# A change to a kernel

A Trainium2 kernel in raw Bass. Each change is traced through the code before it is run; then its result is given, and at the end why.

## The inputs

From the reference program:

~~~python
kernel_name = 'mk_hybrid_d1_jaxref_r8_d9f480'
~~~

The reference program's inputs, by name, type and shape:

~~~text
L0_attn_a_x: float32 [1, 2048, 128]
L0_attn_a_W_Q: float32 [128, 128]
L0_attn_a_W_K: float32 [128, 128]
L0_attn_a_W_V: float32 [128, 128]
L0_attn_a_W_O: float32 [128, 128]
L0_attn_b_w_qkv: float32 [384, 128]
L0_attn_b_w_out: float32 [128, 128]
L0_ffn_W_r: float32 [128, 128]
L0_ffn_W_k: float32 [128, 128]
L0_ffn_W_v: float32 [128, 128]
L0_ffn_mu_r: float32 [128]
L0_ffn_mu_k: float32 [128]
~~~

## The kernel

This version passes the check below. Parts that the changes do not touch are left out, as marked.

~~~python
from contextlib import ExitStack
import numpy as np
import concourse.bass as bass
from concourse import mybir
F32 = mybir.dt.float32
BF16 = mybir.dt.bfloat16
F32R = mybir.dt.float32r
I32 = mybir.dt.int32
ALU = mybir.AluOpType
ACT = mybir.ActivationFunctionType
AX = mybir.AxisListType
P = 128
T = 2048
D = 128
H = 16
HD = D // H
TILES = T // P
CH = 512
NCH = T // CH
TPC = CH // P
G = H // 4
PAIRS = H // 2
EPS = 1e-5
HALVES = 2
PROD_ROWS = HALVES * HALVES * HD
POS_ROWS = 4
SHIFT_ROW = PROD_ROWS + POS_ROWS
ROWS = SHIFT_ROW + HALVES
CONST_ROWS = ROWS - PROD_ROWS
SIDE = 64
BOUND = 30.0
SHIFT = -32.0
V1 = HD + 1
WARM_UP = 2
W_Q, W_K, W_V, W_O, W_R, W_KK, W_VV, W_QKV, W_OUT, MU_R, MU_K = (
    0, 128, 256, 384, 512, 640, 768, 896, 1280, 1408, 1409)
N_W = 1410
W_FIRST = W_O
C_ID, C_SAME, C_TRI, C_BLK, C_HM, C_CQ, C_SQ, C_CK, C_SK = 0, 128, 256, 384, 512, 528, 656, 784, 912
N_C = 1040
C_FIRST = C_TRI
B_ID, B_TRI = 0, 128
N_B = 256
def program(nc, x_in, w_in, c_in, cb_in, krow_in, qrow_in, out):
    with ExitStack() as ctx:
        def sb(name, shape, dt):
            return ctx.enter_context(nc.sbuf_tensor(name, shape, dt))
        def sem(name):
            return ctx.enter_context(nc.semaphore(name))
        ps = ctx.enter_context(nc.psum_tensor("ps", [P, 8, CH], F32))
        probs = sb("probs", [P, 3 * 4 * CH], F32)
# ... lines 52 to 57 left out
        cs = sb("cs", [P, N_C], F32)
        cb = sb("cb", [P, N_B], BF16)
# ... lines 60 to 68 left out
        largest = sb("largest", [1, 1], F32)
        flag = sb("flag", [1, 1], I32)
        warm = sb("warm", [P, 2], F32)
        negmax = sb("negmax", [P, H * TILES], F32)
        omu = sb("omu", [P, 2], F32)
        rden = sb("rden", [P, TILES * H], F32)
        parts_last = sb("parts_last", [P, 2, HALVES, CH], F32)
        with ExitStack() as rows:
            def row_tensor(name):
                return rows.enter_context(nc.sbuf_tensor(name, [P, PAIRS, CH], F32R))
            qr = [row_tensor(f"qr{n}") for n in range(NCH)]
            kr = [row_tensor(f"kr{n}") for n in range(NCH - 1)]
            with nc.sbuf_tensor("parts_mid", [P, 2, 2, HALVES, CH], F32) as parts_mid:
                pass
            kr.append(row_tensor(f"kr{NCH - 1}"))
        parts = [probs[:, 2 * T:3 * T].rearrange("p (s i t) -> p s i t", s=2, i=HALVES), parts_mid[:, 0], parts_mid[:, 1], parts_last]
        scr = sb("scr", [P, 16 * T], F32)
        xt_a = probs[:, 0:T]
        xh_a = probs[:, T:2 * T]
        area = [scr[:, T * i:T * (i + 1)] for i in range(13)]
        (att_t, xh, prev_r, prev_k, mix_rt, mix_k, relu_k, kact, gate_r, spare, xt_b, q_tmp, qft) = area
        k_rot, k_exp, k_relu, k_feat = gate_r, spare, relu_k, kact
# ... lines 91 to 99 left out
        kc = nc.dram_tensor("kc", [NCH, 2, CONST_ROWS, PAIRS, CH], F32, kind="Internal").ap()
        qc = nc.dram_tensor("qc", [NCH, 2, CONST_ROWS, PAIRS, CH], F32, kind="Internal").ap()
        ms = nc.dram_tensor("ms", [2, P, HALVES, P], F32, kind="Internal").ap()
        def sems(names):
            return [sem(s) for s in names.split()]
        x_loaded = [sem(f"x_loaded{n}") for n in range(NCH)]
        x_again = [sem(f"x_again{n}") for n in range(NCH)]
        rows_loaded = [sem(f"rows_loaded{n}") for n in range(NCH)]
        const_copied = [sem(f"const_copied{n}") for n in range(NCH)]
        const_loaded = [sem(f"const_loaded{n}") for n in range(NCH)]
        w_loaded, w_rest, c_loaded, c_rest, cb_loaded, stored = sems("w_loaded w_rest c_loaded c_rest cb_loaded stored")
        ln1_ready = [sem(f"ln1_ready{n}") for n in range(NCH)]
        pool_ready, dve_step = sems("pool_ready dve_step")
        ln_var, ln_rstd, ln_shift, xh_ready, xt_psum, xt_ready = (
            [sem(f"{s}{i}") for i in range(4)] for s in ("ln_var", "ln_rstd", "ln_shift", "xh_ready", "xt_psum", "xt_ready"))
        qk_psum, v_psum, hi_ready, parts_ready, v_ready = sems("qk_psum v_psum hi_ready parts_ready v_ready")
# ... lines 116 to 119 left out
        s_done, exp_done, mask_done, pv_done, ot_ready, o_turned, o_recip, o_norm = sems(
            "s_done exp_done mask_done pv_done ot_ready o_turned o_recip o_norm")
# ... lines 122 to 127 left out
        ident = cs[:, C_ID:C_ID + P]
        block = ctx.enter_context(nc.Block())
        def kbs(c):
            return TPC * (c + 1)
        def kbs_before(c):
            return sum(G * kbs(i) for i in range(c))
        def score_buffer(c, n):
            return 1 if n == 2 * kbs(c) - 1 and n % 3 == 0 else n % 3
        def back(c, n):
            b = score_buffer(c, n)
            here = [n - m for m in range(n) if score_buffer(c, m) == b]
            before = [n + 2 * kbs(i) - m for i in (c, max(c - 1, 0)) for m in range(2 * kbs(i)) if score_buffer(i, m) == b]
            return min(here or before)
        def probs_slot(i):
            if i % 4 == 1:
                return x[:, :, :].rearrange("p t d -> p (t d)").rearrange("p (h q) -> p h q", h=4)
            k = (0, 0, 1, 2)[i % 4]
            return probs[:, k * 4 * CH:(k + 1) * 4 * CH].rearrange("p (h q) -> p h q", h=4)
        def at_least(eng, s, count):
            if count > 0:
                eng.wait_ge(s, count)
        def cols(n):
            return slice(CH * n, CH * (n + 1))
        def tiles(n):
            return slice(TPC * n, TPC * (n + 1))
        def ln_apply(engine, waits, l, n, dst):
            waits.wait_ge(ln_rstd[l], n + 1)
            for j in range(TPC):
                ins = engine.tensor_scalar(dst[:, P * j:P * (j + 1)], x[:, TPC * n + j, :], negmean[:, n, j:j + 1],
                                           rstd[:, n, j:j + 1], ALU.add, ALU.mult)
            ins.then_inc(xh_ready[l] if l != LN1 else ln1_ready[n], 1)
        def each(*stages):
            for stage in stages:
                for n in range(NCH):
                    stage(n)
# ... lines 163 to 167 left out
        def but_first(stage):
            return lambda n: stage(n) if n else None
        def trail(first, second):
            for n in range(NCH + 1):
                if n < NCH:
                    first(n)
                if n:
                    second(n - 1)
        def low(n):
            return n
        def high(n):
            return 4 + n
        def key_blocks(c):
            full = [(kb, 0) for kb in range(TPC * c)]
            diagonal = [(TPC * c + j, P * j) for j in range(TPC)]
            if not full:
                return diagonal
            order = [b for pair in zip(full[:TPC - 1], diagonal) for b in pair]
            return order + diagonal[TPC - 1:] + full[TPC - 1:]
        def masked(c, i):
            return sum(kb >= TPC * c for kb, _ in key_blocks(c)[:i + 1])
        LN1, LN2, LN3, LN4 = range(4)
        ROW_LOADS = 16 * 2 * 2 * HALVES * HALVES
        CONST_LOADS = 16 * 2 * 2
        @block.sync
        def _(sp):
            xd = x_in.rearrange("(t p) d -> p t d", p=P)
            def load_x(n):
                sp.dma_start(x[:, tiles(n), :], xd[:, tiles(n), :]).then_inc(x_loaded[n], 16)
            def copy_constants(n):
                sp.dma_start(kc[n].rearrange("s r j t -> (s r) (j t)"), krow_in[n]).then_inc(const_copied[n], 16)
                sp.dma_start(qc[n].rearrange("s r j t -> (s r) (j t)"), qrow_in[n]).then_inc(const_copied[n], 16)
            def constant_rows(n):
                sp.wait_ge(const_copied[n], 32)
                for s in range(2):
                    a = SIDE * s + PROD_ROWS
                    sp.dma_start(kr[n][a:a + CONST_ROWS, :, :].bitcast(F32), kc[n, s]).then_inc(const_loaded[n], 16)
                    sp.dma_start(qr[n][a:a + CONST_ROWS, :, :].bitcast(F32), qc[n, s]).then_inc(const_loaded[n], 16)
            def product_rows(n):
                for m, (dst, order) in enumerate(((qr, (0, 0, 1, 1)), (kr, (0, 1, 0, 1)))):
                    sp.wait_ge(parts_ready, 2 * n + m + 1)
                    for r, i in enumerate(order):
                        for s in range(2):
                            a = SIDE * s + HD * r
                            sp.dma_start(dst[n][a:a + HD, :, :].bitcast(F32),
                                         parts[n][SIDE * s:SIDE * (s + 1), m, i, :]).then_inc(rows_loaded[n], 16)
            load_x(0)
            sp.dma_start(cs[:, 0:C_FIRST], c_in[:, 0:C_FIRST]).then_inc(c_loaded, 16)
            sp.dma_start(w[:, 0:W_FIRST], w_in[:, 0:W_FIRST]).then_inc(w_loaded, 16)
            load_x(1)
            copy_constants(0)
            load_x(2)
            load_x(3)
            for n in range(1, NCH):
                copy_constants(n)
            constant_rows(0)
            product_rows(0)
            sp.dma_start(cs[:, C_FIRST:N_C], c_in[:, C_FIRST:N_C]).then_inc(c_rest, 16)
            sp.dma_start(w[:, W_FIRST:N_W], w_in[:, W_FIRST:N_W]).then_inc(w_rest, 16)
            sp.dma_start(cb[:, :], cb_in.bitcast(BF16)).then_inc(cb_loaded, 16)
            for n in range(1, NCH - 1):
                product_rows(n)
                constant_rows(n)
            for n in range(1, NCH - 1):
                sp.wait_ge(rows_loaded[n], ROW_LOADS)
            product_rows(NCH - 1)
            constant_rows(NCH - 1)
            sp.wait_ge(flag_ready, 1)
            small = sp.value_load(flag[0:1, 0:1], min_val=0, max_val=1)
            with sp.If(small == 0):
                for n in range(NCH):
                    sp.wait_ge(const_loaded[n], CONST_LOADS)
                sp.wait_ge(g_parts, 2)
                sp.dma_start(ms.rearrange("a p i q -> p a (i q)"), nmp.rearrange("p a i q -> p a (i q)")).then_inc(g_stored, 16)
                sp.wait_ge(g_stored, 16)
                for s in range(2):
                    a = SIDE * s + SHIFT_ROW
                    for n in range(NCH):
                        sp.dma_start(qr[n][a:a + HALVES, :, :].bitcast(F32).rearrange("i j (b q) -> i (j b) q", q=P),
                                     ms[s, 32 * n:32 * (n + 1)].rearrange("p i q -> i p q")).then_inc(g_rows, 16)
            sp.wait_ge(pv_done, 4 + kbs_before(NCH) - 2)
            for n in range(NCH):
                sp.dma_start(x[:, tiles(n), :], xd[:, tiles(n), :]).then_inc(x_again[n], 16)
            od = out.rearrange("(t p) d -> p t d", p=P)
            for n in range(NCH):
                sp.wait_ge(f_added, NCH + n + 1)
                sp.dma_start(od[:, tiles(n), :], x[:, tiles(n), :]).then_inc(stored, 16)
            sp.wait_ge(stored, 16 * NCH)
        @block.gpsimd
        def _(pool):
            nc.gpsimd.memset(neghalf[:], -0.5).then_inc(pool_ready, 1)
            nc.gpsimd.memset(vaug[:], 1.0).then_inc(pool_ready, 1)
            pool.wait_ge(pool_ready, 1)
            def rstd_of(l, n):
                pool.wait_ge(ln_var[l], n + 1)
                nc.gpsimd.tensor_tensor(rstd[:, n], veps[:, n], neghalf[:], ALU.pow).then_inc(ln_rstd[l], 1)
            def shift_of(l, n):
                rstd_of(l, n)
                pool.wait_ge(ln_rstd[l], n + 1)
                nc.gpsimd.tensor_tensor(shift_by[:, n], negmean[:, n], rstd[:, n], ALU.mult).then_inc(ln_shift[l], 1)
            def shift(f, n):
                pool.wait_ge(xt_ready[(LN2, LN4)[f]], n + 1)
                nc.gpsimd.tensor_scalar(prev_r[:, cols(n)], xt_f[:, cols(n)], omu[:, 0:1], 0.0, ALU.mult, ALU.add).then_inc(shifted, 1)
            def turned_qk(n):
                for s, (a, b) in enumerate(((q_rot, q_tmp), (k_rot, k_tmp))):
                    pool.wait_ge((rot_parts_q, rot_parts_k)[s], n + 1)
                    nc.gpsimd.tensor_tensor(a[:, cols(n)], a[:, cols(n)], b[:, cols(n)], ALU.add).then_inc(rot_ready, 1)
            for n in range(NCH):
                rstd_of(LN1, n)
                if n % 2:
                    ln_apply(nc.gpsimd, pool, LN1, n, xh_a[:, cols(n)])
            each(lambda n: shift_of(LN2, n), lambda n: shift(0, n))
            each(lambda n: shift_of(LN3, n))
            for n in range(NCH - 1):
                turned_qk(n)
            each(lambda n: shift_of(LN4, n), lambda n: shift(1, n))
        @block.scalar
        def _(act):
            act.wait_ge(pool_ready, 1)
            nc.scalar.activation(warm[:, 0:1], neghalf[:, 0:1], ACT.Exp).then_inc(exp_done, 3)
            def turned(psum, ready, n, bank, dst):
                act.wait_ge(psum, n + 1)
                nc.scalar.copy(dst, ps[:, bank, :]).then_inc(ready, 1)
            def take_high(n, s):
                act.wait_ge(qk_psum, 2 * n + s + 1)
                nc.scalar.activation(parts[n][:, s, 0, :].bitcast(F32R), ps[:, 4 + 2 * s + n % 2, :], ACT.Copy,
                                     scale=(float(HD) ** -0.5, 1.0)[s]).then_inc(hi_ready, 1)
            def take_values(n):
                act.wait_ge(v_psum, n + 1)
                act.wait_ge(pool_ready, 2)
                nc.scalar.copy(vaug[:, tiles(n), 0:H * V1].rearrange("p t (h v) -> p t h v", h=H)[:, :, :, 0:HD],
                               ps[:, 2 + n % 2, :].rearrange("p (t h v) -> p t h v", t=TPC, h=H)).then_inc(v_ready, 1)
            def take_xt(n):
                turned(xt_psum[LN1], xt_ready[LN1], n, 0, xt_a[:, cols(n)])
            take_xt(0)
            for n in range(NCH):
                take_high(n, 0)
                if n + 1 < NCH:
                    take_xt(n + 1)
                take_high(n, 1)
                take_values(n)
            def exps(c, g):
                k0 = g * kbs(c) + kbs_before(c)
                for i, (kb, w0) in enumerate(key_blocks(c)):
                    slot = probs_slot(i)
                    for u in range(2):
                        n = 2 * i + u
                        if u == 0:
                            act.wait_ge(pv_done, k0 + (i + 1))
                        act.wait_ge(s_done, k0 * 2 + n + 1)
                        b = 2 * score_buffer(c, n)
                        nc.scalar.activation(slot[:, 2 * u:2 * u + 2, w0:CH], ps[:, b:b + 2, w0:CH],
# ... lines 320 to 323 left out
            def ln_act(l, n):
                act.wait_ge(ln_shift[l], n + 1)
                for j in range(TPC):
                    t = TPC * n + j
# ... lines 328 to 330 left out
            def load_table(f):
                nc.scalar.activation(warm[:, 0:1], neghalf[:, 0:1], f)
            def relu(f, n):
                act.wait_ge(fk_psum, NCH * f + n + 1)
                nc.scalar.activation(relu_k[:, cols(n)], ps[:, high(n), :], ACT.Relu).then_inc(relu_ready, 1)
            def gate(f, n):
                act.wait_ge(fr_psum, NCH * f + n + 1)
                nc.scalar.activation(gate_r[:, cols(n)], ps[:, low(n), :], ACT.Sigmoid).then_inc(gate_ready, 1)
            def take_v(n):
                act.wait_ge(bv_psum, n + 1)
                nc.scalar.copy(vb[:, tiles(n), 0:D], ps[:, high(n), :].rearrange("p (t d) -> p t d", t=TPC)).then_inc(bv_ready, 1)
# ... lines 342 to 346 left out
            def turned_f(f, n):
                l = (LN2, LN4)[f]
                turned(xt_psum[l], xt_ready[l], n, low(n), xt_f[:, 1 + CH * n:1 + CH * (n + 1)])
            def last_gate(n):
                gate(0, n)
                if n == NCH - 1:
                    load_table(ACT.Exp)
            def turned_att(n):
                turned(att_psum, att_ready, n, low(n), att_t[:, cols(n)])
# ... lines 356 to 370 left out
        def _(dve):
            steps = [0]
            def then(ins):
                steps[0] += 1
                ins.then_inc(dve_step, 1)
                dve.wait_ge(dve_step, steps[0])
            def ln_stats(l, n):
                for j in range(TPC):
                    steps[0] += 1
                    nc.vector.bn_stats(stats[:, n, j, :], x[:, TPC * n + j, :]).then_inc(dve_step, 1)
                for j in range(TPC):
                    dve.wait_ge(dve_step, steps[0] - TPC + 1 + j)
                    ins = nc.vector.bn_aggr(mv[:, n, j, :], stats[:, n, j, :])
                then(ins)
                nc.vector.tensor_scalar(negmean[:, n], mv[:, n, :, 0], -1.0, None, ALU.mult)
                nc.vector.tensor_scalar(veps[:, n], mv[:, n, :, 1], EPS, None, ALU.add).then_inc(ln_var[l], 1)
            def ln1_stats(n):
                dve.wait_ge(x_loaded[n], 16)
                ln_stats(LN1, n)
            def ln1_apply(n):
                if n % 2 == 0:
                    ln_apply(nc.vector, dve, LN1, n, xh_a[:, cols(n)])
            def low_half(n, s):
                dve.wait_ge(hi_ready, 2 * n + s + 1)
                nc.vector.scalar_tensor_tensor(parts[n][:, s, 1, :], ps[:, 4 + 2 * s + n % 2, :], (float(HD) ** -0.5, 1.0)[s],
                                               parts[n][:, s, 0, :], ALU.mult, ALU.subtract).then_inc(parts_ready, 1)
            def bound(step):
                if step == 0:
                    dve.wait_ge(gram_psum, 1)
                    for i in range(2):
                        ins = nc.vector.tensor_tensor(gram[:, i, :], ps[:, 1, P * i:P * (i + 1)], cs[:, C_SAME:C_SAME + P], ALU.mult)
                    ins.then_inc(gram_ready, 1)
                if step == 1:
                    dve.wait_ge(turns_psum, 1)
                    then(nc.vector.tensor_copy(gram[:, 2, :], ps[:, 1, 0:P]))
                    then(nc.vector.tensor_tensor(gram[:, 2, :], ps[:, 1, P:2 * P], gram[:, 2, :], ALU.mult))
                    nc.vector.tensor_reduce(fourth[:, :], gram[:, 2, :], AX.X, ALU.add).then_inc(fourth_ready, 1)
                if step == 2:
                    dve.wait_ge(bound_psum, 1)
                    then(nc.vector.tensor_reduce(largest[:, :], ps[0:1, 1, 0:P], AX.X, ALU.max))
                    nc.vector.tensor_scalar(flag[0:1, 0:1], largest[:, :], (BOUND * float(HD) ** 0.5 / D) ** 4, None,
                                            ALU.is_le).then_inc(flag_ready, 1)
            nc.vector.memset(ot[:], 1.0).then_inc(ot_ready, 1)
            nc.vector.memset(o_inv[:], 1.0).then_inc(o_norm, 1)
            ln1_stats(0)
            ln1_stats(1)
            ln1_apply(0)
            for n in range(NCH):
                low_half(n, 0)
                low_half(n, 1)
                if n + 2 < NCH:
                    ln1_stats(n + 2)
                    ln1_apply(n + 2)
                if n < 3:
                    bound(n)
            dve.wait_ge(w_rest, 16)
            nc.vector.tensor_scalar(omu[:, :], w[:, MU_R:MU_K + 1], -1.0, 1.0, ALU.mult, ALU.add)
            dve.wait_ge(flag_ready, 1)
            small = dve.value_load(flag[0:1, 0:1], min_val=0, max_val=1)
            with dve.If(small == 0):
                nc.vector.memset(warm[:, 1:2], 0.0).then_inc(g_max, 2)
                for qb in range(TILES):
                    for h in range(H):
                        dve.wait_ge(g_scores, H * qb + h + 1)
                        column = P * (h % 2) + 32 * (qb // TPC) + TPC * (h // 2) + qb % TPC
                        nc.vector.tensor_reduce(negmax[:, column:column + 1],
                                                ps[:, 4 * (h % 2):4 * (h % 2) + 4, :].rearrange("p b n -> p (b n)")[:, 0:(qb + 1) * P],
                                                AX.X, ALU.max, negate=True).then_inc(g_max, 1)
                for a in range(2):
                    dve.wait_ge(g_turned, a + 1)
# ... lines 441 to 443 left out
                    dve.wait_ge(g_step, 2 * a + 2)
                    nc.vector.tensor_tensor(nmp[:, a, 1, :], nmt[:, a, :], nmp[:, a, 0, :], ALU.subtract).then_inc(g_parts, 1)
            def normalize(c, g):
                dve.wait_ge(o_turned, G * c + g + 1)
                sums = ps[:, 7, :].rearrange("p (a r) -> p a r", r=32)
                nc.vector.reciprocal(o_inv[:], sums[:, :, HD]).then_inc(o_recip, 1)
                dve.wait_ge(o_recip, G * c + g + 1)
                a = P * (G * c + g)
                nc.vector.tensor_tensor(att[:, a:a + P].rearrange("p (a v) -> p a v", v=HD), sums[:, :, 0:HD],
                                        o_inv[:].unsqueeze(2).broadcast_to([P, 4 * TPC, HD]), ALU.mult).then_inc(o_norm, 1)
            def group(c, g):
                k0 = g * kbs(c) + kbs_before(c)
                for i, (kb, w0) in enumerate(key_blocks(c)):
                    if kb < TPC * c:
                        continue
                    slot = probs_slot(i)[:, :, w0:w0 + P]
                    dve.wait_ge(exp_done, k0 * 2 + (3 + 2 * (i + 1)))
                    nc.vector.tensor_tensor(slot, slot, cs[:, C_TRI:C_TRI + P].unsqueeze(1).broadcast_to([P, 4, P]),
                                            ALU.min).then_inc(mask_done, 1)
                    if masked(c, i) == 3:
                        normalize(c, g)
                dve.wait_ge(pv_done, k0 + (4 + kbs(c)))
                nc.vector.tensor_copy(ot[:], ps[:, 6, :]).then_inc(ot_ready, 1)
            dve.wait_ge(c_rest, 16)
            for c in range(NCH):
                for g in range(G):
                    group(c, g)
            nc.vector.memset(vb[:, :, D:D + 1], 1.0)
            nc.vector.memset(xt_f[:, 0:1], 0.0)
            nc.vector.tensor_scalar(w_mu[:, 0], w[:, W_KK:W_KK + D], w[:, MU_K:MU_K + 1], None, ALU.mult)
            nc.vector.tensor_scalar(w_mu[:, 1], w[:, W_KK:W_KK + D], omu[:, 1:2], None, ALU.mult).then_inc(mu_ready, 1)
            normalize(NCH, 0)
            def add_y(n):
                dve.wait_ge(x_again[n], 16)
                dve.wait_ge(y_psum, n + 1)
                nc.vector.tensor_tensor(x[:, tiles(n), :], ps[:, high(n), :].rearrange("p (t d) -> p t d", t=TPC), x[:, tiles(n), :],
                                        ALU.add).then_inc(y_added, 1)
                dve.wait_ge(y_added, n + 1)
                ln_stats(LN2, n)
            def mix_r(f, n):
                dve.wait_ge(shifted, NCH * f + n + 1)
                nc.vector.scalar_tensor_tensor(mix_rt[:, cols(n)], xt_f[:, 1 + CH * n:1 + CH * (n + 1)], w[:, MU_R:MU_R + 1],
                                               prev_r[:, cols(n)], ALU.mult, ALU.add).then_inc(mixed, 1)
            def k_squared(f, n):
                dve.wait_ge(relu_ready, NCH * f + n + 1)
                nc.vector.scalar_tensor_tensor(kact[:, cols(n)], ps[:, high(n), :], 0.0, relu_k[:, cols(n)],
                                               ALU.max, ALU.mult).then_inc(kact_ready, 1)
            def add_mix(f, n, l):
                dve.wait_ge(gate_ready, NCH * f + n + 1)
                dve.wait_ge(fv_psum, NCH * f + n + 1)
                then(nc.vector.tensor_tensor(gate_r[:, cols(n)], ps[:, high(n), :], gate_r[:, cols(n)], ALU.mult))
                nc.vector.tensor_tensor(x[:, tiles(n), :], x[:, tiles(n), :], gate_r[:, cols(n)].rearrange("p (t d) -> p t d", t=TPC),
                                        ALU.add).then_inc(f_added, 1)
                if l is not None:
                    dve.wait_ge(f_added, NCH * f + n + 1)
# ... lines 499 to 539 left out
            def add_y2(n):
                dve.wait_ge(y2_psum, n + 1)
                nc.vector.tensor_tensor(x[:, tiles(n), :], ps[:, high(n), :].rearrange("p (t d) -> p t d", t=TPC), x[:, tiles(n), :],
                                        ALU.add).then_inc(y2_added, 1)
                dve.wait_ge(y2_added, n + 1)
                ln_stats(LN4, n)
# ... lines 546 to 549 left out
        def _(pe):
            def turn(src, bank, done):
                for j in range(TPC):
                    ins = nc.tensor.transpose(ps[:, bank, P * j:P * (j + 1)], src[:, P * j:P * (j + 1)], ident)
                ins.then_inc(done, 1)
            def natural(bank, src, c0):
                for j in range(TPC):
                    ins = nc.tensor.matmul(ps[:, bank, P * j:P * (j + 1)], src[:, P * j:P * (j + 1)], w[:, c0:c0 + D],
                                           start=True, stop=True)
                return ins
            def turn_ln1(n):
                pe.wait_ge(ln1_ready[n], 1)
                at_least(pe, xt_ready[LN1], n)
                turn(xh_a[:, cols(n)], 0, xt_psum[LN1])
            def query_or_key(n, s):
                pe.wait_ge(xt_ready[LN1], n + 1)
                if n >= 2:
                    pe.wait_ge(parts_ready, 2 * (n - 2) + s + 1)
                nc.tensor.matmul(ps[:, 4 + 2 * s + n % 2, :], w[:, (W_Q, W_K)[s]:(W_Q, W_K)[s] + D], xt_a[:, cols(n)],
                                 start=True, stop=True).then_inc(qk_psum, 1)
            def values(n):
                at_least(pe, v_ready, n - 1)
                natural(2 + n % 2, xt_a[:, cols(n)], W_V).then_inc(v_psum, 1)
            def gram_products():
                for i, c0 in enumerate((W_Q, W_K)):
                    ins = nc.tensor.matmul(ps[:, 1, P * i:P * (i + 1)], w[:, c0:c0 + D], w[:, c0:c0 + D], start=True, stop=True)
                ins.then_inc(gram_psum, 1)
            def fourth_powers():
                pe.wait_ge(gram_ready, 1)
                for i in range(2):
                    ins = nc.tensor.matmul(ps[:, 1, P * i:P * (i + 1)], gram[:, i, :], gram[:, 1 - i, :], start=True, stop=True)
                ins.then_inc(turns_psum, 1)
            def sum_of_heads():
                pe.wait_ge(fourth_ready, 1)
                nc.tensor.matmul(ps[0:1, 1, 0:P], fourth[:, :], cs[:, C_SAME:C_SAME + P], start=True, stop=True).then_inc(bound_psum, 1)
            pe.wait_ge(c_loaded, 16)
            nc.tensor.transpose(ps[:, 7, 0:P], ident, ident).then_inc(pv_done, 4)
            pe.wait_ge(w_loaded, 16)
            gram_products()
            for _ in range(WARM_UP):
                nc.tensor.matmul(ps[:, 7, 0:W_FIRST], ident, w[:, 0:W_FIRST], start=True, stop=True)
            def wait_rows(n):
                pe.wait_ge(const_loaded[n], CONST_LOADS)
                pe.wait_ge(rows_loaded[n], ROW_LOADS)
            turn_ln1(0)
            for n in range(NCH):
                query_or_key(n, 0)
                if n + 1 < NCH:
                    turn_ln1(n + 1)
                query_or_key(n, 1)
                values(n)
                if n == 1:
                    fourth_powers()
                if n == 2:
                    sum_of_heads()
            pe.wait_ge(flag_ready, 1)
            small = pe.value_load(flag[0:1, 0:1], min_val=0, max_val=1)
            with pe.If(small == 0):
                pe.wait_ge(v_ready, NCH)
                pe.wait_ge(parts_ready, 2 * NCH)
                pe.wait_ge(cb_loaded, 16)
                for n in range(NCH):
                    wait_rows(n)
                for qb in range(TILES):
                    for h in range(H):
                        a, j = SIDE * (h % 2), h // 2
                        pe.wait_ge(g_max, H * qb + h + 1)
# ... lines 617 to 622 left out
                        nc.tensor.matmul(ps[:, bank, k1 - k0 - P:k1 - k0], cb[:, B_ID:B_ID + P], cb[:, B_TRI:B_TRI + P],
                                         start=False, stop=True, skip_group_check=True).then_inc(g_scores, 1)
                pe.wait_ge(g_max, H * TILES + 2)
                for a in range(2):
                    nc.tensor.transpose(ps[:, a, 0:P], negmax[:, P * a:P * (a + 1)], ident).then_inc(g_turned, 1)
                pe.wait_ge(g_parts, 2)
                pe.wait_ge(g_rows, 16 * 2 * NCH)
            def score(c, g, i, u):
                kb, w0 = key_blocks(c)[i]
                k0 = g * kbs(c) + kbs_before(c)
                n = 2 * i + u
                pe.wait_ge(exp_done, k0 * 2 + (n - back(c, n) + 4))
                for v in range(2):
                    a, j = SIDE * v, 2 * g + u
                    ins = nc.tensor.matmul(ps[:, 2 * score_buffer(c, n) + v, w0:CH],
                                           kr[kb // TPC][a:a + ROWS, j, P * (kb % TPC):P * (kb % TPC + 1)],
                                           qr[c][a:a + ROWS, j, w0:CH], start=True, stop=True)
                ins.then_inc(s_done, 1)
            def weigh(c, g, i):
# ... lines 642 to 653 left out
            def turn_sums(c, g):
                pe.wait_ge(ot_ready, G * c + g + 1)
                pe.wait_ge(o_norm, G * c + g + 1)
                for j in range(TPC):
                    ins = nc.tensor.transpose(ps[:, 7, P * j:P * (j + 1)], ot[:, P * j:P * (j + 1)], ident)
                ins.then_inc(o_turned, 1)
            def group(c, g, nxt):
                for i in range(2, kbs(c)):
                    score(c, g, i, 0)
                    weigh(c, g, i - 2)
                    score(c, g, i, 1)
                    if i == 2:
                        turn_sums(c, g)
                if nxt is not None and nxt[0] != c:
                    wait_rows(nxt[0])
                for j in range(2):
                    if nxt is not None:
                        score(*nxt, j, 0)
                    weigh(c, g, kbs(c) - 2 + j)
                    if nxt is not None:
                        score(*nxt, j, 1)
            pe.wait_ge(v_ready, NCH)
            pe.wait_ge(parts_ready, 2 * NCH)
            wait_rows(0)
            for i in range(2):
                for u in range(2):
                    score(0, 0, i, u)
            for c in range(NCH):
                for g in range(G):
                    group(c, g, (c, g + 1) if g + 1 < G else (c + 1, 0) if c + 1 < NCH else None)
            def stage(ready, free):
                for s, count in (ready, free):
                    at_least(pe, s, count)
            def turn_att(n):
                stage((o_norm, G * (n + 1) + 2), (exp_done, 3 + 2 * kbs_before(NCH)))
                for j in range(TPC):
                    for g in range(G):
                        a = P * (1 + G * n + g) + 32 * j
                        ins = nc.tensor.matmul(ps[32 * g:32 * (g + 1), low(n), P * j:P * (j + 1)], att[:, a:a + 32], ident,
                                               start=True, stop=True)
                ins.then_inc(att_psum, 1)
            def project(n):
                stage((att_ready, n + 1), (o_norm, G * NCH + 2) if n == NCH - 1 else (ot_ready, G * NCH + 1))
                natural(high(n), att_t[:, cols(n)], W_O).then_inc(y_psum, 1)
            def turn_ln2(n):
                stage((xh_ready[LN2], n + 1), (att_ready, n + 1))
                turn(xh[:, cols(n)], low(n), xt_psum[LN2])
            def mix_k_in(f, n):
                stage((xt_ready[(LN2, LN4)[f]], n + 1), ((y_added, y2_added)[f], n + 1))
                pe.wait_ge(mu_ready, 1)
                for i in range(2):
                    ins = nc.tensor.matmul(ps[:, high(n), :], w_mu[:, i], xt_f[:, CH * n + 1 - i:CH * (n + 1) + 1 - i],
                                           start=(i == 0), stop=(i == 1))
                ins.then_inc(fk_psum, 1)
            def mix_r_in(f, n):
                stage((mixed, NCH * f + n + 1), (xt_ready[(LN2, LN4)[f]], n + 1))
                ins = natural(low(n), mix_rt[:, cols(n)], W_R)
                ins.then_inc(fr_psum, 1)
            def mix_out(f, n):
                stage((kact_ready, NCH * f + n + 1), (kact_ready, NCH * f + n + 1))
                natural(high(n), kact[:, cols(n)], W_VV).then_inc(fv_psum, 1)
            def turn_ln3(n):
                stage((xh_ready[LN3], n + 1), (gate_ready, n + 1))
                turn(xh[:, cols(n)], low(n), xt_psum[LN3])
            def q_b(n):
                stage((xt_ready[LN3], n + 1), (f_added, n + 1))
                natural(high(n), xt_b[:, cols(n)], W_QKV).then_inc(bq_psum, 1)
            def k_b(n):
                stage((xt_ready[LN3], n + 1), (xt_ready[LN3], n + 1))
                natural(low(n), xt_b[:, cols(n)], W_QKV + D).then_inc(bk_psum, 1)
            def v_b(n):
                stage((xt_ready[LN3], n + 1), (rot_parts_q, n + 1))
                natural(high(n), xt_b[:, cols(n)], W_QKV + 2 * D).then_inc(bv_psum, 1)
            def turn_q(n):
                stage((feat_ready, 2 * n + 1), (rot_parts_k, n + 1))
                turn(q_feat[:, cols(n)], low(n), qft_psum)
# ... lines 730 to 744 left out
            def turn_heads(n):
                stage((n_ready, n + 1), (n_ready, n // 2 + 1))
                turn(heads_out[:, cols(n)], low(n), nt_psum)
            def project_b(n):
                stage((nt_ready, n + 1), (n_ready, high(n) // 2 + 1))
                natural(high(n), att_t[:, cols(n)], W_OUT).then_inc(y2_psum, 1)
            def turn_ln4(n):
                stage((xh_ready[LN4], n + 1), (nt_ready, n + 1))
                turn(xh[:, cols(n)], low(n), xt_psum[LN4])
            turn_att(0)
            turn_sums(NCH, 0)
            project(0)
            turn_att(1)
            for n in range(2, NCH):
                turn_att(n)
                project(n - 1)
            turn_ln2(0)
            project(NCH - 1)
            mix_k_in(0, 0)
            def keep_clock(count, bank):
                for _ in range(count):
                    nc.tensor.matmul(ps[:, bank, 0:2 * P], cb[:, B_ID:B_ID + P], cb[:, 0:2 * P], start=True, stop=True)
            def mix_rv(f, n):
                mix_r_in(f, n)
                mix_out(f, n)
            in_turn(but_first(turn_ln2), but_first(lambda n: mix_k_in(0, n)), lambda n: mix_rv(0, n), None, None, turn_ln3, lambda n: (q_b(n), k_b(n)))
            each(v_b, lambda n: (turn_q(n), summarize(n)),
                 numerators)
# ... lines 773 to 783 left out
def constants():
    f = np.float32
    def high(a):
        return (np.ascontiguousarray(a, f).view(np.uint32) & np.uint32(0xFFFFF000)).view(f)
    def bits(a):
        return (np.ascontiguousarray(a, f).view(np.uint32) >> np.uint32(16)).astype(np.uint16)
# ... lines 790 to 802 left out
    cb = np.zeros((P, N_B), f)
# ... lines 804 to 813 left out
    return c, bits(cb), np.ascontiguousarray(krows), np.ascontiguousarray(qrows)
def kernel(L0_attn_a_x, L0_attn_a_W_Q, L0_attn_a_W_K, L0_attn_a_W_V, L0_attn_a_W_O, L0_attn_b_w_qkv, L0_attn_b_w_out,
           L0_ffn_W_r, L0_ffn_W_k, L0_ffn_W_v, L0_ffn_mu_r, L0_ffn_mu_k):
    import concourse.bacc as bacc
    from concourse.bass_utils import run_bass_kernel_spmd
    nc = bacc.Bacc("TRN2", target_bir_lowering=False, num_devices=1)
    w_q, w_k = (np.asarray(m).reshape(PAIRS, 2, HD, D).transpose(1, 2, 0, 3).reshape(D, D) for m in (L0_attn_a_W_Q, L0_attn_a_W_K))
    weights = np.concatenate(
        [np.asarray(m).T for m in (w_q, w_k, L0_attn_a_W_V, L0_attn_a_W_O, L0_ffn_W_r, L0_ffn_W_k,
                                   L0_ffn_W_v, L0_attn_b_w_qkv, L0_attn_b_w_out)]
        + [np.asarray(L0_ffn_mu_r)[:, None], np.asarray(L0_ffn_mu_k)[:, None]], axis=1)
    consts, consts_b, krows, qrows = constants()
    arrays = {
# ... lines 827 to 830 left out
    args = [nc.dram_tensor(name, a.shape, mybir.dt.from_np(a.dtype), kind="ExternalInput").ap() for name, a in arrays.items()]
    out = nc.dram_tensor("out_y", (T, D), F32, kind="ExternalOutput").ap()
# ... lines 833 to 836 left out
~~~

## The check

Each version is built for the chip and then run in the instruction-level simulator with its race detector on. The run must end, and the outputs must be finite and agree with the reference within bounds. A version can fail by a data race, a semaphore race, a deadlock, NaN or inf, wrong values, a read of memory that it has not written, or a refusal by the build. The simulator fills memory that was never written with NaN and refuses most reads of bytes that still belong to an earlier tile.

## Change 1, to the kernel above

~~~diff
--- before.py
+++ after.py
@@ -32,13 +32,14 @@
 SHIFT = -32.0
 V1 = HD + 1
 WARM_UP = 2
+KEEP = 8
 W_Q, W_K, W_V, W_O, W_R, W_KK, W_VV, W_QKV, W_OUT, MU_R, MU_K = (
-    0, 128, 256, 384, 512, 640, 768, 896, 1280, 1408, 1409)
-N_W = 1410
+    0, 256, 512, 640, 768, 896, 1024, 1152, 1536, 1664, 1665)
+N_W = 1666
 W_FIRST = W_O
 C_ID, C_SAME, C_TRI, C_BLK, C_HM, C_CQ, C_SQ, C_CK, C_SK = 0, 128, 256, 384, 512, 528, 656, 784, 912
 N_C = 1040
-C_FIRST = C_TRI
+C_FIRST = C_BLK
 B_ID, B_TRI = 0, 128
 N_B = 256
 def program(nc, x_in, w_in, c_in, cb_in, krow_in, qrow_in, out):
@@ -72,6 +73,7 @@
         negmax = sb("negmax", [P, H * TILES], F32)
         omu = sb("omu", [P, 2], F32)
         rden = sb("rden", [P, TILES * H], F32)
+        parts_first = sb("parts_first", [P, 2, CH], F32)
         parts_last = sb("parts_last", [P, 2, HALVES, CH], F32)
         with ExitStack() as rows:
             def row_tensor(name):
@@ -81,7 +83,10 @@
             with nc.sbuf_tensor("parts_mid", [P, 2, 2, HALVES, CH], F32) as parts_mid:
                 pass
             kr.append(row_tensor(f"kr{NCH - 1}"))
-        parts = [probs[:, 2 * T:3 * T].rearrange("p (s i t) -> p s i t", s=2, i=HALVES), parts_mid[:, 0], parts_mid[:, 1], parts_last]
+        parts = [None, parts_mid[:, 0], parts_mid[:, 1], parts_last]
+        first_q = [probs[:, 2 * T + CH * s:2 * T + CH * (s + 1)] for s in range(2)]
+        first_k_high = [probs[:, 2 * T + CH * (2 + s):2 * T + CH * (3 + s)] for s in range(2)]
+        first_k_low = [parts_first[:, s] for s in range(2)]
         scr = sb("scr", [P, 16 * T], F32)
         xt_a = probs[:, 0:T]
         xh_a = probs[:, T:2 * T]
@@ -105,7 +110,7 @@
         x_loaded = [sem(f"x_loaded{n}") for n in range(NCH)]
         x_again = [sem(f"x_again{n}") for n in range(NCH)]
         rows_loaded = [sem(f"rows_loaded{n}") for n in range(NCH)]
-        const_copied = [sem(f"const_copied{n}") for n in range(NCH)]
+        const_copied = [sem(f"const_copied{n}") for n in range(2)]
         const_loaded = [sem(f"const_loaded{n}") for n in range(NCH)]
         w_loaded, w_rest, c_loaded, c_rest, cb_loaded, stored = sems("w_loaded w_rest c_loaded c_rest cb_loaded stored")
         ln1_ready = [sem(f"ln1_ready{n}") for n in range(NCH)]
@@ -188,24 +193,33 @@
             return sum(kb >= TPC * c for kb, _ in key_blocks(c)[:i + 1])
         LN1, LN2, LN3, LN4 = range(4)
         ROW_LOADS = 16 * 2 * 2 * HALVES * HALVES
+        FIRST_LOADS = 16 * 2 * 2 * HALVES
         CONST_LOADS = 16 * 2 * 2
+        def halves_before(n):
+            return 2 * (n + 1) if n else 0
         @block.sync
         def _(sp):
             xd = x_in.rearrange("(t p) d -> p t d", p=P)
             def load_x(n):
                 sp.dma_start(x[:, tiles(n), :], xd[:, tiles(n), :]).then_inc(x_loaded[n], 16)
-            def copy_constants(n):
-                sp.dma_start(kc[n].rearrange("s r j t -> (s r) (j t)"), krow_in[n]).then_inc(const_copied[n], 16)
-                sp.dma_start(qc[n].rearrange("s r j t -> (s r) (j t)"), qrow_in[n]).then_inc(const_copied[n], 16)
             def constant_rows(n):
-                sp.wait_ge(const_copied[n], 32)
+                sp.wait_ge(const_copied[min(n, 1)], 32)
                 for s in range(2):
                     a = SIDE * s + PROD_ROWS
                     sp.dma_start(kr[n][a:a + CONST_ROWS, :, :].bitcast(F32), kc[n, s]).then_inc(const_loaded[n], 16)
                     sp.dma_start(qr[n][a:a + CONST_ROWS, :, :].bitcast(F32), qc[n, s]).then_inc(const_loaded[n], 16)
+            def first_rows():
+                for s in range(2):
+                    a, b = SIDE * s, SIDE * s + PROD_ROWS // 2
+                    sp.wait_ge(parts_ready, 2 * s + 1)
+                    sp.dma_start(qr[0][a:b, :, :].bitcast(F32), first_q[s]).then_inc(rows_loaded[0], 16)
+                    sp.dma_start(qr[0][b:a + PROD_ROWS, :, :].bitcast(F32), first_q[s]).then_inc(rows_loaded[0], 16)
+                    sp.wait_ge(parts_ready, 2 * s + 2)
+                    sp.dma_start(kr[0][a:b, :, :].bitcast(F32), first_k_high[s]).then_inc(rows_loaded[0], 16)
+                    sp.dma_start(kr[0][b:a + PROD_ROWS, :, :].bitcast(F32), first_k_low[s]).then_inc(rows_loaded[0], 16)
             def product_rows(n):
-                for m, (dst, order) in enumerate(((qr, (0, 0, 1, 1)), (kr, (0, 1, 0, 1)))):
-                    sp.wait_ge(parts_ready, 2 * n + m + 1)
+                for m, (dst, order) in enumerate(((qr, (0, 1, 0, 1)), (kr, (0, 0, 1, 1)))):
+                    sp.wait_ge(parts_ready, halves_before(n) + m + 1)
                     for r, i in enumerate(order):
                         for s in range(2):
                             a = SIDE * s + HD * r
@@ -214,20 +228,16 @@
             load_x(0)
             sp.dma_start(cs[:, 0:C_FIRST], c_in[:, 0:C_FIRST]).then_inc(c_loaded, 16)
             sp.dma_start(w[:, 0:W_FIRST], w_in[:, 0:W_FIRST]).then_inc(w_loaded, 16)
-            load_x(1)
-            copy_constants(0)
-            load_x(2)
-            load_x(3)
             for n in range(1, NCH):
-                copy_constants(n)
+                load_x(n)
+            sp.dma_start(cb[:, :], cb_in.bitcast(BF16)).then_inc(cb_loaded, 16)
             constant_rows(0)
-            product_rows(0)
-            sp.dma_start(cs[:, C_FIRST:N_C], c_in[:, C_FIRST:N_C]).then_inc(c_rest, 16)
-            sp.dma_start(w[:, W_FIRST:N_W], w_in[:, W_FIRST:N_W]).then_inc(w_rest, 16)
-            sp.dma_start(cb[:, :], cb_in.bitcast(BF16)).then_inc(cb_loaded, 16)
+            first_rows()
             for n in range(1, NCH - 1):
                 product_rows(n)
                 constant_rows(n)
+            sp.dma_start(cs[:, C_FIRST:N_C], c_in[:, C_FIRST:N_C]).then_inc(c_rest, 16)
+            sp.dma_start(w[:, W_FIRST:N_W], w_in[:, W_FIRST:N_W]).then_inc(w_rest, 16)
             for n in range(1, NCH - 1):
                 sp.wait_ge(rows_loaded[n], ROW_LOADS)
             product_rows(NCH - 1)
@@ -285,11 +295,19 @@
         def _(act):
             act.wait_ge(pool_ready, 1)
             nc.scalar.activation(warm[:, 0:1], neghalf[:, 0:1], ACT.Exp).then_inc(exp_done, 3)
+            for i, (a, b) in enumerate(((0, 1), (1, NCH))):
+                for dst, src in ((kc, krow_in), (qc, qrow_in)):
+                    nc.scalar.dma_start(dst[a:b].rearrange("n s r j t -> (n s r) (j t)"),
+                                        src[a:b].rearrange("n r t -> (n r) t")).then_inc(const_copied[i], 16)
             def turned(psum, ready, n, bank, dst):
                 act.wait_ge(psum, n + 1)
                 nc.scalar.copy(dst, ps[:, bank, :]).then_inc(ready, 1)
+            def first_high(s, m):
+                act.wait_ge(qk_psum, 2 * s + m + 1)
+                nc.scalar.activation((first_q, first_k_high)[m][s].bitcast(F32R), ps[:, 4 + 2 * s + m, :], ACT.Copy,
+                                     scale=(float(HD) ** -0.5, 1.0)[m]).then_inc(hi_ready, 1)
             def take_high(n, s):
-                act.wait_ge(qk_psum, 2 * n + s + 1)
+                act.wait_ge(qk_psum, halves_before(n) + s + 1)
                 nc.scalar.activation(parts[n][:, s, 0, :].bitcast(F32R), ps[:, 4 + 2 * s + n % 2, :], ACT.Copy,
                                      scale=(float(HD) ** -0.5, 1.0)[s]).then_inc(hi_ready, 1)
             def take_values(n):
@@ -300,7 +318,12 @@
             def take_xt(n):
                 turned(xt_psum[LN1], xt_ready[LN1], n, 0, xt_a[:, cols(n)])
             take_xt(0)
-            for n in range(NCH):
+            for s in range(2):
+                for m in range(2):
+                    first_high(s, m)
+            take_xt(1)
+            take_values(0)
+            for n in range(1, NCH):
                 take_high(n, 0)
                 if n + 1 < NCH:
                     take_xt(n + 1)
@@ -390,8 +413,13 @@
             def ln1_apply(n):
                 if n % 2 == 0:
                     ln_apply(nc.vector, dve, LN1, n, xh_a[:, cols(n)])
+            def first_low(s, m):
+                dve.wait_ge(hi_ready, 2 * s + m + 1)
+                a, high, low = ((SIDE, first_q[s], first_q[s]), (0, first_k_high[s], first_k_low[s]))[m]
+                nc.vector.scalar_tensor_tensor(low[a:P, :], ps[a:P, 4 + 2 * s + m, :], (float(HD) ** -0.5, 1.0)[m],
+                                               high[a:P, :], ALU.mult, ALU.subtract).then_inc(parts_ready, 1)
             def low_half(n, s):
-                dve.wait_ge(hi_ready, 2 * n + s + 1)
+                dve.wait_ge(hi_ready, halves_before(n) + s + 1)
                 nc.vector.scalar_tensor_tensor(parts[n][:, s, 1, :], ps[:, 4 + 2 * s + n % 2, :], (float(HD) ** -0.5, 1.0)[s],
                                                parts[n][:, s, 0, :], ALU.mult, ALU.subtract).then_inc(parts_ready, 1)
             def bound(step):
@@ -413,18 +441,22 @@
             nc.vector.memset(ot[:], 1.0).then_inc(ot_ready, 1)
             nc.vector.memset(o_inv[:], 1.0).then_inc(o_norm, 1)
             ln1_stats(0)
+            ln1_apply(0)
             ln1_stats(1)
-            ln1_apply(0)
-            for n in range(NCH):
+            dve.wait_ge(c_loaded, 16)
+            bound(0)
+            ln1_stats(2)
+            for s in range(2):
+                for m in range(2):
+                    first_low(s, m)
+            ln1_apply(2)
+            bound(1)
+            ln1_stats(3)
+            for n in range(1, NCH):
                 low_half(n, 0)
                 low_half(n, 1)
-                if n + 2 < NCH:
-                    ln1_stats(n + 2)
-                    ln1_apply(n + 2)
-                if n < 3:
-                    bound(n)
-            dve.wait_ge(w_rest, 16)
-            nc.vector.tensor_scalar(omu[:, :], w[:, MU_R:MU_K + 1], -1.0, 1.0, ALU.mult, ALU.add)
+                if n == 1:
+                    bound(2)
             dve.wait_ge(flag_ready, 1)
             small = dve.value_load(flag[0:1, 0:1], min_val=0, max_val=1)
             with dve.If(small == 0):
@@ -464,10 +496,14 @@
                         normalize(c, g)
                 dve.wait_ge(pv_done, k0 + (4 + kbs(c)))
                 nc.vector.tensor_copy(ot[:], ps[:, 6, :]).then_inc(ot_ready, 1)
-            dve.wait_ge(c_rest, 16)
             for c in range(NCH):
                 for g in range(G):
                     group(c, g)
+            dve.wait_ge(c_rest, 16)
+            dve.wait_ge(w_rest, 16)
+            nc.vector.tensor_scalar(omu[:, :], w[:, MU_R:MU_K + 1], -1.0, 1.0, ALU.mult, ALU.add).then_inc(dve_step, 1)
+            steps[0] += 1
+            dve.wait_ge(dve_step, steps[0])
             nc.vector.memset(vb[:, :, D:D + 1], 1.0)
             nc.vector.memset(xt_f[:, 0:1], 0.0)
             nc.vector.tensor_scalar(w_mu[:, 0], w[:, W_KK:W_KK + D], w[:, MU_K:MU_K + 1], None, ALU.mult)
@@ -561,17 +597,21 @@
                 pe.wait_ge(ln1_ready[n], 1)
                 at_least(pe, xt_ready[LN1], n)
                 turn(xh_a[:, cols(n)], 0, xt_psum[LN1])
+            def first_query_or_key(s, m):
+                pe.wait_ge(xt_ready[LN1], 1)
+                a = (W_Q, W_K)[m] + P * s
+                nc.tensor.matmul(ps[:, 4 + 2 * s + m, :], w[:, a:a + P], xt_a[:, 0:CH],
+                                 start=True, stop=True).then_inc(qk_psum, 1)
             def query_or_key(n, s):
                 pe.wait_ge(xt_ready[LN1], n + 1)
-                if n >= 2:
-                    pe.wait_ge(parts_ready, 2 * (n - 2) + s + 1)
-                nc.tensor.matmul(ps[:, 4 + 2 * s + n % 2, :], w[:, (W_Q, W_K)[s]:(W_Q, W_K)[s] + D], xt_a[:, cols(n)],
+                pe.wait_ge(parts_ready, (2 * s + n % 2 + 1) if n < 3 else halves_before(n - 2) + s + 1)
+                nc.tensor.matmul(ps[:, 4 + 2 * s + n % 2, :], w[:, (W_Q, W_K)[s] + SIDE:(W_Q, W_K)[s] + SIDE + D], xt_a[:, cols(n)],
                                  start=True, stop=True).then_inc(qk_psum, 1)
             def values(n):
                 at_least(pe, v_ready, n - 1)
                 natural(2 + n % 2, xt_a[:, cols(n)], W_V).then_inc(v_psum, 1)
             def gram_products():
-                for i, c0 in enumerate((W_Q, W_K)):
+                for i, c0 in enumerate((W_Q + SIDE, W_K + SIDE)):
                     ins = nc.tensor.matmul(ps[:, 1, P * i:P * (i + 1)], w[:, c0:c0 + D], w[:, c0:c0 + D], start=True, stop=True)
                 ins.then_inc(gram_psum, 1)
             def fourth_powers():
@@ -584,30 +624,38 @@
                 nc.tensor.matmul(ps[0:1, 1, 0:P], fourth[:, :], cs[:, C_SAME:C_SAME + P], start=True, stop=True).then_inc(bound_psum, 1)
             pe.wait_ge(c_loaded, 16)
             nc.tensor.transpose(ps[:, 7, 0:P], ident, ident).then_inc(pv_done, 4)
+            for _ in range(WARM_UP):
+                nc.tensor.matmul(ps[:, 7, 0:3 * P], ident, cs[:, 0:3 * P], start=True, stop=True)
             pe.wait_ge(w_loaded, 16)
             gram_products()
-            for _ in range(WARM_UP):
-                nc.tensor.matmul(ps[:, 7, 0:W_FIRST], ident, w[:, 0:W_FIRST], start=True, stop=True)
             def wait_rows(n):
                 pe.wait_ge(const_loaded[n], CONST_LOADS)
-                pe.wait_ge(rows_loaded[n], ROW_LOADS)
+                pe.wait_ge(rows_loaded[n], ROW_LOADS if n else FIRST_LOADS)
+            def keep_clock(count, bank):
+                for _ in range(count):
+                    nc.tensor.matmul(ps[:, bank, 0:2 * P], cb[:, B_ID:B_ID + P], cb[:, 0:2 * P], start=True, stop=True)
             turn_ln1(0)
-            for n in range(NCH):
+            for s in range(2):
+                for m in range(2):
+                    first_query_or_key(s, m)
+            turn_ln1(1)
+            fourth_powers()
+            values(0)
+            for n in range(1, NCH):
                 query_or_key(n, 0)
                 if n + 1 < NCH:
                     turn_ln1(n + 1)
                 query_or_key(n, 1)
                 values(n)
                 if n == 1:
-                    fourth_powers()
-                if n == 2:
                     sum_of_heads()
+            pe.wait_ge(cb_loaded, 16)
+            keep_clock(KEEP, 0)
             pe.wait_ge(flag_ready, 1)
             small = pe.value_load(flag[0:1, 0:1], min_val=0, max_val=1)
             with pe.If(small == 0):
                 pe.wait_ge(v_ready, NCH)
-                pe.wait_ge(parts_ready, 2 * NCH)
-                pe.wait_ge(cb_loaded, 16)
+                pe.wait_ge(parts_ready, halves_before(NCH))
                 for n in range(NCH):
                     wait_rows(n)
                 for qb in range(TILES):
@@ -632,6 +680,8 @@
                 k0 = g * kbs(c) + kbs_before(c)
                 n = 2 * i + u
                 pe.wait_ge(exp_done, k0 * 2 + (n - back(c, n) + 4))
+                if c == 0:
+                    keep_clock(1, 2 * score_buffer(c, n))
                 for v in range(2):
                     a, j = SIDE * v, 2 * g + u
                     ins = nc.tensor.matmul(ps[:, 2 * score_buffer(c, n) + v, w0:CH],
@@ -673,7 +723,8 @@
                     if nxt is not None:
                         score(*nxt, j, 1)
             pe.wait_ge(v_ready, NCH)
-            pe.wait_ge(parts_ready, 2 * NCH)
+            pe.wait_ge(parts_ready, halves_before(NCH))
+            keep_clock(KEEP, 6)
             wait_rows(0)
             for i in range(2):
                 for u in range(2):
@@ -761,9 +812,6 @@
             turn_ln2(0)
             project(NCH - 1)
             mix_k_in(0, 0)
-            def keep_clock(count, bank):
-                for _ in range(count):
-                    nc.tensor.matmul(ps[:, bank, 0:2 * P], cb[:, B_ID:B_ID + P], cb[:, 0:2 * P], start=True, stop=True)
             def mix_rv(f, n):
                 mix_r_in(f, n)
                 mix_out(f, n)
@@ -817,7 +865,8 @@
     import concourse.bacc as bacc
     from concourse.bass_utils import run_bass_kernel_spmd
     nc = bacc.Bacc("TRN2", target_bir_lowering=False, num_devices=1)
-    w_q, w_k = (np.asarray(m).reshape(PAIRS, 2, HD, D).transpose(1, 2, 0, 3).reshape(D, D) for m in (L0_attn_a_W_Q, L0_attn_a_W_K))
+    w_q, w_k = (np.asarray(m).reshape(PAIRS, 2, HD, D).transpose(1, 2, 0, 3).reshape(2, 1, SIDE, D).repeat(2, 1).reshape(2 * D, D)
+                for m in (L0_attn_a_W_Q, L0_attn_a_W_K))
     weights = np.concatenate(
         [np.asarray(m).T for m in (w_q, w_k, L0_attn_a_W_V, L0_attn_a_W_O, L0_ffn_W_r, L0_ffn_W_k,
                                    L0_ffn_W_v, L0_attn_b_w_qkv, L0_attn_b_w_out)]
~~~

### Trace

1. Hunks in order.
- Constants: `KEEP`; `W_*` offsets move (W_V 512, W_O 640, N_W 1666); `C_FIRST` becomes 384.
- `parts_first` added; `parts[0]` replaced by `first_q`, `first_k_high` and `first_k_low`.
- `const_copied` shrinks to two semaphores.
- Sync: `first_rows`, `halves_before`, row orders (0,1,0,1)/(0,0,1,1); `cb` loads early, `c_rest`/`w_rest` later.
- Scalar: constant copies as two pairs of DMAs; `first_high`; new first trip.
- Vector: `first_low`, reordered LN1/bound; `omu` and the `c_rest`/`w_rest` waits move behind the groups.
- Tensor: `first_query_or_key` on banks 4 to 7, new guards, warm-up on `cs`, `keep_clock` on banks 0, 6 and score banks.
- Host: W_Q and W_K rows duplicated per side.

2. Does the duplicated layout give the right rows? The host reshape gives 64-row blocks s0, s0, s1, s1, so columns `W_Q + P*s` hold side s twice, and `W_Q + SIDE` for 128 columns holds s0, s1. `first_high` writes high parts on all 128 partitions. `first_low(s,0)` has a=64, so `first_q[s]` is high on 0-63 and low on 64-127. Copying it to `[16, 8, 512]` puts partition 8d+j at row d, pair j: rows high, low. Done twice, that is order (0,1,0,1). The key side has high, high, low, low. The four products are all present. `product_rows` uses the same orders for n≥1. Closed.

3. Do the counts agree? `halves_before` gives 0, 4, 6, 8, 10. The first trip makes four increments on `qk_psum`, `hi_ready` and `parts_ready`, and each later n makes two, total 10. `first_rows` waits for 1, 2, 3, 4, matching (0,0),(0,1),(1,0),(1,1). It issues 8 DMAs: 128 = `FIRST_LOADS`. `const_copied[0]` and `[1]` each get two DMAs and are awaited at the full 32. Closed.

4. Are the PSUM banks free when rewritten? n=1 writes bank 5 (s=0), held by (0,1), and waits 2; bank 7 waits 4. n=2 writes bank 4, waits 1, and bank 6, waits 3. n=3 writes bank 5, waits `halves_before(1)+1` = 5, and bank 7, waits 6. Each `parts_ready` increment comes after the vector wait on `hi_ready`, so the scalar read is also over. Closed by the new `parts_ready` wait.

5. Can the new early order deadlock? Vector: stats 0, apply 0, stats 1, `bound(0)` needing `gram_psum`, which the PE issues after `w_loaded` and before any LN1 turn. Then stats 2, four `first_low` needing scalar `first_high`, which needs only `xt_ready` 1 on the PE side. `ln1_apply(2)` needs `ln_rstd` 3 from the pool, which has `ln_var` 3. `bound(1)` needs `fourth_powers`, placed after `turn_ln1(1)`, which needs the pool's `ln1_ready[1]`. `bound(2)` needs `sum_of_heads` at n=1, whose `fourth_ready` was sent earlier. No cycle.

6. Does `keep_clock` overwrite live data? On bank 0 the last reader is `take_xt(3)`; `query_or_key(3,0)` waited for `xt_ready` 4. On bank 6 the last reader is `low_half(2,1)`; `parts_ready` 10 precedes. In `score` it follows the `exp_done` wait that frees the buffer, writes only the even bank, columns 0:256, and the score matmul restarts with `start=True` over the columns it writes. Bank 1 is not touched. `cb` is loaded, since `cb_loaded` is awaited first. What `weigh` does on bank 6 is partly left out; the bank already held matmul data before.

7. Is the mask available once `c_rest` is awaited late? `C_TRI` is 256:384 and now lies inside `C_FIRST` = 384. The vector engine waits `c_loaded` before `bound(0)`. The warm-up reads `cs[:, 0:384]` after `c_loaded`. Closed.

8. Is `omu` written before use? The write now follows `w_rest`, is awaited through `dve_step` before `w_mu`, and the pool's `shift(0, n)` follows `xt_ready[LN2]`, which depends on later vector work. Closed.

9. Space: 4096 bytes for `parts_first` plus 1024 for `w`. The total cannot be formed, as declarations are left out.

10. Who orders the rest of `w` before the tensor engine reads it? The write is `sp.dma_start(w[:, W_FIRST:N_W], ...).then_inc(w_rest, 16)`, columns 640 to 1665. The first PE reader is `project(0)`: `natural(high(n), att_t[:, cols(n)], W_O)`, columns 640 to 767. No printed PE line waits on `w_rest`. Before the change the vector engine waited `w_rest` ahead of the groups, so any later `ot_ready` carried the order. Now `dve.wait_ge(w_rest, 16)` stands after all groups.

11. Which values does `project(0)` wait for? `att_ready` ≥ 1 and `ot_ready` ≥ 4·4+1 = 17. `ot_ready` is 1 from the memset plus one per group; the sixteenth group's `tensor_copy` makes it 17, before the moved wait. `att_ready` 1 follows `turn_att(0)`, which needs `o_norm` 6, reached inside the groups. `turn_sums(NCH, 0)` needs `ot_ready` 17 and `o_norm` 17: 1 plus sixteen `normalize` calls inside groups, again before the wait. Only `o_norm` 18, from `normalize(NCH, 0)`, follows `w_rest`; `turn_att(3)` and `project(3)` use it. The PE order is turn_att(0), turn_sums, project(0), turn_att(1), turn_att(2), project(1), turn_att(3). So `project(0)` and `project(1)` read W_O with no chain from `w_rest`.

12. Could another edge cover it? The same sync queue later issues the n=3 row DMAs, and the PE waits `rows_loaded[3]` and `const_loaded[3]`. The Trainium skill, on DMA, states that completion is not FIFO per issuing engine and that only the full semaphore count shows that all data landed. A 128-partition load uses 16 engines, while the row copies have slowest dimension 8 or 6 on one side, so at most 8 engines. They cannot stand in for `w_rest`. The sync code itself waits `rows_loaded[1]` and `[2]` before reusing that memory from its own queue. Parts of the scalar queue and `weigh` are left out; the printed lines show no such wait, and neither consumes `w`. The edge stays missing.

13. Weighing: rows, counts, banks and early ordering close. The one fault is the moved `w_rest` wait, leaving the DMA write of W_O unordered with the PE read in `project(0)`. In time the load lands far earlier, so values would be right, but a race detector should see two unordered accesses. The forecast is a data race; doubt remains over whether the detector takes same-queue DMA completion as ordering.

Verdict before the run: it fails with a data race (chance of passing: 27 in 100).

### Result

The version failed with a data race.

~~~text
RaceCondition: Single-core race (core 0)
READ(w) without proper synchronization with prior op WRITE(w) that updates w_rest to 16, but this READ only waited on w_rest >= 0. The prior op is SDMA packets on HWDGE queue of SP (qSPDynamicHW) engines 0,1,2,3,4,5,6,7,8,9,10,11,12,13,14,15 (#60 on engine 0).
Prior Instruction I-123 :  SP DMACopy out=[dt.float32@w_set+640:[[1666, 128], [1, 1026]]] in=[dt.float32@in_weights_set+640:[[1666, 128], [1, 1026]]] queue=qSPDynamicHW mode=Copy oob_is_err=True cce_op=AluOpType.bypass single_packet=False ant_dge_precooked=True  update:S[w_rest]+=16
Current Instruction I-5847 :  PE Matmult wait:S[ot_ready]>=17 out=[dt.float32@ps_set+2048:[[4096, 128], [1, 128]]] in=[dt.float32@w_set+640:[[1666, 128], [1, 128]], dt.float32@scr_set:[[32768, 128], [1, 128]]] start_tensor_calc=True stop_tensor_calc=True tile_size=(128, 128) tile_position=(0, 0) 
~~~

## Trying a fix

Steps 10 and 11 found this: I-123 is the `w_rest` load from column 640, and I-5847, waiting on `ot_ready` >= 17, is `project(0)`. The tensor engine needs its own `w_rest` wait; placed before `project(0)`, it also covers `project(1)` and leaves the groups unblocked.

~~~diff
--- before.py
+++ after.py
@@ -805,4 +805,5 @@
             turn_att(0)
             turn_sums(NCH, 0)
+            pe.wait_ge(w_rest, 16)
             project(0)
             turn_att(1)
~~~

The wait demands the load's full 16 before the first tensor read of W_O, and queue order covers every later one. The load has one increment and sync issues it before waiting on anything the attention groups produce, so no deadlock or count changes. The remaining doubt is a second race hidden behind the first, likely in left-out readers of the late part of `cs`; printed vector readers still follow `c_rest`. Chance of passing: 86 in 100.

The patched version passed the check.

The run confirms that the missing wait was the only fault the check could see; the patched version was not run on a chip. The patch cures the fault and keeps the later vector waits. It gives up only the chance that `project(0)` starts before the load lands, which was the race. The doubt over readers of the late `cs` was a guess at left-out lines; no race showed there. The try's remark that printed vector readers follow `c_rest` is wrong: they take `C_SAME` and `C_TRI`, which `c_loaded` covers, and no printed line reads `cs` from column 384 on.

## Why change 1 failed

Before the change the vector engine's wait stood ahead of the groups, so each group's `ot_ready` carried that order to the tensor engine. After the change nothing on a chip enforces it either: the load is issued before the n=3 row DMAs that the tensor engine awaits, but their counts do not show that all of it has landed. A stale read is possible; how likely it is was not measured.

The trace in hindsight. The forecast was right, by the real cause. Steps 10 and 11 decided it, and step 12 rightly excluded the row loads as substitutes.

The result settles step 13's doubt: the later row DMAs of the same queue, which the tensor engine awaits and which use at most eight engines, did not count as ordering for the detector. The patched version passing also answers, for the check, the concerns about banks, counts, early order and space in steps 3 to 6 and 9.

Step 6 on `weigh` and step 12's "neither consumes `w`" leaned on left-out lines; step 13's "lands far earlier" is a timing guess, not run.

To carry over. When a wait on a DMA semaphore is moved later on one engine, list the other engines that read the loaded bytes and check that each of them, before its read, waits for at least one value that is reached only after the moved wait, or waits on the DMA semaphore itself.
